# A change to a kernel

A Trainium2 kernel in Tile for eight cores. Each change is traced through the code before it is run; then its result is given, and at the end why.

## The kernel

This version passes the check below.

~~~python
import math
import concourse.bass as bass
import concourse.tile as tile
from concourse import mybir
F32 = mybir.dt.float32
BF16 = mybir.dt.bfloat16
I16 = mybir.dt.int16
I32 = mybir.dt.int32
ALU = mybir.AluOpType
ACTF = mybir.ActivationFunctionType
AX = mybir.AxisListType
N_CORES = 8
HEADS, HD, D = 16, 16, 256
OWN = 1024
NKT = 16
NPAIR = 8
LN2 = math.log(2.0)
QSCALE = 0.25 * 128.0 / LN2
EXP_SCALE = LN2 / 128.0
MARGIN = 70.0
SHIFTS = (0, 43, 85)
Y_BIAS = 16045.7606
D_KTS = (1, 4, 7, 10, 13)
GROUPS5 = (((0, 2), 1), ((3, 5), 4), ((6, 8), 7), ((9, 11), 10), ((12, 14, 15), 13))
def input_shard_spec():
    return {"L0_attn_x": (("core_a", "core_b"), None, None)}
def kernel(tc, ins, outs):
    nc = tc.nc
    out = outs[0]
    xf = ins["L0_attn_x"][:, :, :].flatten_outer_dims()
    pid = nc.sync.partition_id()
    cst = tc.alloc_tile_pool(name="cst", bufs=1)
    wrk = tc.alloc_tile_pool(name="wrk", bufs=3)
    pp = tc.alloc_tile_pool(name="pp", bufs=11)
    pd = tc.alloc_tile_pool(name="pd", bufs=4)
    ps_a = tc.alloc_tile_pool(name="ps_a", bufs=2, space=bass.MemoryType.PSUM)
    ps_d = tc.alloc_tile_pool(name="ps_d", bufs=3, space=bass.MemoryType.PSUM)
    ps_o = tc.alloc_tile_pool(name="ps_o", bufs=1, space=bass.MemoryType.PSUM)
    pools = [ps_o, ps_d, ps_a, pd, pp, wrk, cst]
    nc.scalar.preload_act_table_set("natural_log_exp_and_others")
    def misc_ps(shape, dtype=F32):
        return ps_d.tile(shape, dtype, tag="d", name="misc")
    def big_ps(shape):
        return ps_a.tile(shape, F32, tag="a", name="big")
    x_sb = cst.tile([128, 16, D], BF16, name="x_sb")
    own0 = nc.sync.snap((pid % 2) * OWN)
    oth0 = nc.sync.snap(OWN - (pid % 2) * OWN)
    for g in range(4):
        base = own0 if g < 2 else oth0
        rows = xf[bass.ds(base + (g % 2) * 512, 512), :]
        nc.sync.dma_start(
            out=x_sb[:, g * 4 : g * 4 + 4, :],
            in_=rows.rearrange("(t p) d -> p t d", p=128),
        )
    wraw = {}
    for nm in ("w_k", "w_q", "w_v", "w_o"):
        t = cst.tile([128, 2, D], BF16, name=nm)
        nc.scalar.dma_start(out=t[:], in_=ins["L0_attn_" + nm][:, :].rearrange("(c p) i -> p c i", p=128))
        wraw[nm] = t
    wf_raw = cst.tile([128, 2, D], BF16, name="wf_raw")
    nc.gpsimd.dma_start(out=wf_raw[:], in_=ins["L0_ffn_weight"][:, :].rearrange("(c p) i -> p c i", p=128))
    dw = cst.tile([128, 2, 8], BF16, name="dw")
    nc.gpsimd.dma_start(out=dw[:], in_=ins["L0_ffn_delta_w"][:, :].rearrange("(c p) i -> p c i", p=128))
    bias_sb = cst.tile([1, D], BF16, name="bias_sb")
    nc.gpsimd.dma_start(out=bias_sb[:], in_=ins["L0_ffn_bias"][:].rearrange("(a i) -> a i", a=1))
    da = cst.tile([128, 1], BF16, name="da")
    nc.gpsimd.dma_start(out=da[:], in_=ins["L0_ffn_delta_act"][:].rearrange("(a i) -> a i", a=1).to_broadcast([128, 1]))
    ones_f = cst.tile([128, 128], F32, name="ones_f")
    nc.vector.memset(ones_f[:], 1.0)
    id_f = cst.tile([128, 128], F32, name="id_f")
    nc.gpsimd.affine_select(out=id_f[:], in_=ones_f[:], compare_op=ALU.is_equal, fill=0.0, base=0,
                            pattern=[[-1, 128]], channel_multiplier=1)
    eps_t = cst.tile([128, 1], F32, name="eps_t")
    nc.vector.memset(eps_t[:], 1e-5)
    tiny_t = cst.tile([128, 1], F32, name="tiny_t")
    nc.vector.memset(tiny_t[:], 1e-18)
    ident = cst.tile([128, 128], BF16, name="ident")
    nc.vector.tensor_copy(ident[:], id_f[:])
    wqt = cst.tile([128, 2, HEADS, 32], BF16, name="wqt")
    wkt = cst.tile([128, 2, HEADS, 32], BF16, name="wkt")
    e_k = cst.tile([128, 64], BF16, name="e_k")
    ones512 = cst.tile([128, 512], BF16, name="ones512")
    v_sb = cst.tile([128, NKT, HEADS, 32], BF16, name="v_sb")
    cpl = cst.tile([128, 8, HEADS, 32], BF16, name="cpl")
    sel = cst.tile([128, 2, 17], BF16, name="sel")
    nc.gpsimd.memset(cpl[:], 0.0)
    def late_constants():
        nc.gpsimd.memset(wkt[:], 0.0)
        nc.gpsimd.memset(wqt[:], 0.0)
        nc.gpsimd.memset(e_k[:], 0.0)
        nc.gpsimd.memset(e_k[0:1, 16:17], 1.0)
        nc.gpsimd.memset(e_k[0:1, 48:49], 1.0)
        nc.gpsimd.memset(ones512[:], 1.0)
        nc.gpsimd.memset(v_sb[:, :, :, 16:32], 1.0)
        for j in range(2):
            nc.gpsimd.tensor_add(sel[:, j, :], ident[:, 32 * j : 32 * j + 17],
                                 ident[:, 64 + 32 * j : 64 + 32 * j + 17])
    mv = cst.tile([128, 16, 2], F32, name="mv")
    rstd = cst.tile([128, 16], F32, name="rstd")
    nbias = cst.tile([128, 16], F32, name="nbias")
    xt = cst.tile([128, 2, 2048], BF16, name="xt")
    def layernorm(g):
        for t in range(4 * g, 4 * g + 4):
            st = wrk.tile([128, 6], F32, tag="bn", name="st")
            nc.vector.bn_stats(st[:], x_sb[:, t, :])
            nc.vector.bn_aggr(mv[:, t, :], st[:])
        sl = slice(4 * g, 4 * g + 4)
        lnv = wrk.tile([128, 4], F32, tag="lnv", name="lnv")
        nc.scalar.activation(lnv[:], mv[:, sl, 1], ACTF.Ln, bias=eps_t[:])
        nc.scalar.activation(rstd[:, sl], lnv[:], ACTF.Exp, scale=-0.5)
        nc.vector.scalar_tensor_tensor(nbias[:, sl], mv[:, sl, 0], -1.0, rstd[:, sl], op0=ALU.mult, op1=ALU.mult)
        xn_bf = wrk.tile([128, 4, D], BF16, tag="xn", name="xn_bf", bufs=2)
        for t in range(4 * g, 4 * g + 4):
            eng = nc.vector if t % 4 < 2 else nc.gpsimd
            eng.tensor_scalar(xn_bf[:, t - 4 * g, :], x_sb[:, t, :], rstd[:, t : t + 1], nbias[:, t : t + 1],
                              op0=ALU.mult, op1=ALU.add)
        tp = misc_ps([128, 2, 512], BF16)
        for fc in range(2):
            for i in range(4):
                nc.tensor.transpose(tp[:, fc, i * 128 : (i + 1) * 128],
                                    xn_bf[:, i, fc * 128 : (fc + 1) * 128], ident[:])
        nc.scalar.copy(xt[:, :, g * 512 : (g + 1) * 512], tp[:])
    def transpose_w(src):
        tp = misc_ps([128, 2, D], BF16)
        for fc in range(2):
            for c in range(2):
                nc.tensor.transpose(tp[:, fc, c * 128 : (c + 1) * 128], src[:, c, fc * 128 : (fc + 1) * 128], ident[:])
        return tp
    def simple_t(nm):
        t = cst.tile([128, 2, D], BF16, name=nm + "t")
        nc.vector.tensor_copy(t[:], transpose_w(wraw[nm])[:])
        return t
    def pad_heads(dst, src):
        for fc in range(2):
            nc.gpsimd.tensor_copy(dst[:, fc, :, 0:16], src[:, fc, :].rearrange("p (h d) -> p h d", h=HEADS))
    wkf = simple_t("w_k")
    wqf = simple_t("w_q")
    k2 = cst.tile([128, 16, HEADS], F32, name="k2")
    q2 = cst.tile([128, 8, HEADS], F32, name="q2")
    def norms2(wt, t2, dst):
        ps = misc_ps([128, 2, D])
        for i in range(2):
            t = 2 * t2 + i
            for fc in range(2):
                nc.tensor.matmul(ps[:, i, :], lhsT=xt[:, fc, t * 128 : (t + 1) * 128], rhs=wt[:, fc, :],
                                 start=fc == 0, stop=fc == 1)
        sq = wrk.tile([128, 2, D], F32, tag="sq", name="sq")
        nc.scalar.activation(sq[:], ps[:], ACTF.Square)
        nc.vector.tensor_reduce(dst, sq[:].rearrange("p t (h d) -> p t h d", h=HEADS), axis=AX.X, op=ALU.add)
    for g in range(4):
        layernorm(g)
        for t2 in (2 * g, 2 * g + 1):
            norms2(wkf, t2, k2[:, 2 * t2 : 2 * t2 + 2, :])
            if g < 2:
                norms2(wqf, t2, q2[:, 2 * t2 : 2 * t2 + 2, :])
        if g == 0:
            late_constants()
            pad_heads(wkt, wkf)
            pad_heads(wqt, wqf)
    def shifts():
        kmx = cst.tile([128, HEADS], F32, name="kmx")
        nc.vector.tensor_reduce(kmx[:], k2[:].rearrange("p t h -> p h t"), axis=AX.X, op=ALU.max)
        tp = misc_ps([16, 128])
        nc.tensor.transpose(tp[:], kmx[:], id_f[:])
        km1 = cst.tile([16, 1], F32, name="km1")
        nc.vector.tensor_reduce(km1[:], tp[:], axis=AX.X, op=ALU.max)
        kd = cst.tile([16, 16], F32, name="kd")
        nc.vector.tensor_scalar_mul(kd[:], id_f[0:16, 0:16], km1[:])
        kb = misc_ps([128, 16])
        nc.tensor.matmul(kb[:], lhsT=ones_f[0:16, :], rhs=kd[:], start=True, stop=True)
        lnk = cst.tile([128, HEADS], F32, name="lnk")
        nc.scalar.activation(lnk[:], kb[:], ACTF.Ln, bias=tiny_t[:])
        lnq = cst.tile([128, 8, HEADS], F32, name="lnq")
        nc.scalar.activation(lnq[:], q2[:], ACTF.Ln, bias=tiny_t[:])
        nc.vector.tensor_add(lnq[:], lnq[:], lnk[:].unsqueeze(1).to_broadcast([128, 8, HEADS]))
        nc.scalar.activation(lnq[:], lnq[:], ACTF.Exp, scale=0.5)
        nc.vector.tensor_scalar(cpl[:, :, :, 16], lnq[:], -1.0, 4.0 * MARGIN, op0=ALU.mult, op1=ALU.add)
    qts, kts = [], []
    for p in range(NPAIR):
        qts.append(cst.tile([128, OWN], BF16, name=f"qt{p}"))
        kts.append(cst.tile([128, OWN], BF16, name=f"kt{p}"))
    xt_kt = xt[:].rearrange("p f (a b t) -> p f a b t", b=2, t=128)
    def proj_k(p):
        ps = big_ps([128, 2, 512])
        for m in range(2):
            for fc in range(2):
                for c in range(2):
                    nc.tensor.matmul(ps[64 * c : 64 * c + 64, m, :],
                                     lhsT=wkt[:, fc, 2 * p : 2 * p + 2, :].rearrange("p h d -> p (h d)"),
                                     rhs=xt_kt[:, fc, 4 * m : 4 * m + 4, c, :], start=fc == 0, stop=False)
            for c in range(2):
                nc.tensor.matmul(ps[64 * c : 64 * c + 64, m, :], lhsT=e_k[:], rhs=ones512[:], start=False, stop=True)
        nc.scalar.copy(kts[p][:], ps[:].rearrange("p a b -> p (a b)"))
    def proj_q(p, qb, eng):
        ps = misc_ps([128, 512])
        for fc in range(2):
            for c in range(2):
                o = ps[64 * c : 64 * c + 64, :]
                nc.tensor.matmul(o, lhsT=wqt[:, fc, 2 * p : 2 * p + 2, :].rearrange("p h d -> p (h d)"),
                                 rhs=xt[:, fc, qb * 512 : (qb + 1) * 512], start=fc == 0, stop=fc == 1)
            if fc == 1:
                continue
            for t in range(4):
                for c in range(2):
                    o = ps[64 * c : 64 * c + 64, :]
                    nc.tensor.matmul(o[:, t * 128 : (t + 1) * 128],
                                     lhsT=cpl[:, qb * 4 + t, 2 * p : 2 * p + 2, :].rearrange("p h d -> p (h d)"),
                                     rhs=ident[:], start=False, stop=False)
            yield
        dst = qts[p][:, qb * 512 : (qb + 1) * 512]
        if eng == "act":
            nc.scalar.mul(dst, ps[:], QSCALE)
        else:
            nc.vector.tensor_scalar_mul(dst, ps[:], QSCALE)
        yield
    def proj_v(k4):
        ps = big_ps([128, 4, D])
        for i in range(4):
            kt = 4 * k4 + i
            for fc in range(2):
                nc.tensor.matmul(ps[:, i, :], lhsT=xt[:, fc, kt * 128 : (kt + 1) * 128], rhs=wvt[:, fc, :],
                                 start=fc == 0, stop=fc == 1)
        src = ps[:].rearrange("p k (h d) -> p (k h) d", h=HEADS)
        dst = v_sb[:, 4 * k4 : 4 * k4 + 4, :, 0:16].rearrange("p k h d -> p (k h) d")
        nc.scalar.copy(dst, src)
    v_x = cst.tile([128, len(D_KTS), 2, HEADS, 32], BF16, name="v_x")
    def scaled_v(i):
        for z in range(2):
            nc.gpsimd.tensor_scalar(v_x[:, i, z, :, :], v_sb[:, D_KTS[i], :, :], 2.0 ** (-SHIFTS[z + 1] / 128.0), 0.0,
                                    op0=ALU.mult, op1=ALU.add)
    shifts()
    for _ in proj_q(0, 0, "dve"):
        pass
    proj_k(0)
    wvt = simple_t("w_v")
    for k in range(4):
        proj_v(k)
    for i in range(len(D_KTS)):
        scaled_v(i)
    for p in range(1, NPAIR):
        proj_k(p)
    wot = simple_t("w_o")
    def fp4_quant(xs, dst_q, n):
        mg = wrk.tile([128, n], I32, tag="mg", name="mg", bufs=1)
        nc.vector.tensor_single_scalar(mg[:], xs.bitcast(I32), 0x7F800000, op=ALU.bitwise_and)
        mgf = wrk.tile([128, n], F32, tag="mgf", name="mgf", bufs=1)
        nc.vector.tensor_scalar(mgf[:], mg[:].bitcast(F32), 1.0, 1.5 * 2.0**22, op0=ALU.max, op1=ALU.mult)
        nc.gpsimd.tensor_add(xs, xs, mgf[:])
        nc.gpsimd.tensor_sub(dst_q, xs, mgf[:])
        yield
        yield
    def block_scale(src3, nb, scale_out, inv_out, fac):
        am = wrk.tile([128, nb], F32, tag="am", name="am")
        nc.vector.tensor_reduce(am[:], src3, axis=AX.X, op=ALU.max, apply_absolute_value=True)
        nc.vector.tensor_scalar_max(am[:], am[:], 1e-30)
        ei = wrk.tile([128, nb], I32, tag="ei", name="ei")
        nc.vector.tensor_single_scalar(ei[:], am[:].bitcast(I32), 0x7F800000, op=ALU.bitwise_and)
        nc.vector.tensor_scalar_mul(scale_out, ei[:].bitcast(F32), 0.25)
        sf = wrk.tile([128, nb], F32, tag="sf", name="sf")
        if fac is None:
            nc.vector.tensor_copy(sf[:], scale_out)
        elif fac.shape[-1] == 1:
            nc.vector.tensor_scalar_mul(sf[:], scale_out, fac)
        else:
            nc.vector.tensor_mul(sf[:], scale_out, fac)
        nc.vector.reciprocal(inv_out, sf[:])
        return sf
    def exp2_tanh(dst, src, n):
        a = wrk.tile([128, n], F32, tag="et", name="et")
        nc.scalar.activation(a[:], src, ACTF.Exp, scale=8.0)
        nc.vector.tensor_scalar_add(a[:], a[:], 1.0)
        nc.vector.reciprocal(a[:], a[:])
        nc.vector.tensor_scalar(a[:], a[:], -LN2, 0.5 * LN2, op0=ALU.mult, op1=ALU.add)
        nc.scalar.activation(dst, a[:], ACTF.Exp)
    fac_a = cst.tile([128, 1], F32, name="fac_a")
    exp2_tanh(fac_a[:], da[:], 1)
    fac_w = cst.tile([128, 16], F32, name="fac_w")
    exp2_tanh(fac_w[:], dw[:].rearrange("p c b -> p (c b)"), 16)
    wfq = cst.tile([128, 2, D], BF16, name="wfq")
    wft = cst.tile([128, 2, D], BF16, name="wft")
    def ffn_weight():
        n = 2 * D
        w32 = wrk.tile([128, n], F32, tag="xs", name="w32", bufs=2)
        src3 = wf_raw[:].rearrange("p c (b k) -> p (c b) k", k=32)
        sc = wrk.tile([128, 16], F32, tag="sc", name="sc")
        inv = wrk.tile([128, 16], F32, tag="inv", name="inv")
        sf = block_scale(src3, 16, sc[:], inv[:], fac_w[:])
        nc.vector.tensor_scalar_mul(sf[:], sf[:], fac_a[:])
        w3 = w32[:].rearrange("p (b k) -> p b k", k=32)
        nc.gpsimd.tensor_mul(w3, src3, inv[:].unsqueeze(2).to_broadcast([128, 16, 32]))
        nc.gpsimd.tensor_scalar(w32[:], w32[:], 6.0, -6.0, op0=ALU.min, op1=ALU.max)
        yield
        yield
        yield
        q = wrk.tile([128, n], F32, tag="q", name="q", bufs=2)
        yield from fp4_quant(w32[:], q[:], n)
        nc.gpsimd.tensor_mul(wfq[:].rearrange("p c (b k) -> p (c b) k", k=32), q[:].rearrange("p (b k) -> p b k", k=32),
                             sf[:].unsqueeze(2).to_broadcast([128, 16, 32]))
        yield
        yield
        yield
        nc.vector.tensor_copy(wft[:], transpose_w(wfq)[:])
        yield
    xq_t = cst.tile([128, 2, OWN], BF16, name="xq_t")
    def ffn_act(t2):
        n = 2 * D
        xs = wrk.tile([128, n], F32, tag="xs", name="xs", bufs=2)
        for i in range(2):
            t = 2 * t2 + i
            nc.gpsimd.tensor_scalar(xs[:, i * D : (i + 1) * D], x_sb[:, t, :], rstd[:, t : t + 1], nbias[:, t : t + 1],
                                    op0=ALU.mult, op1=ALU.add)
        yield
        x3 = xs[:].rearrange("p (b k) -> p b k", k=32)
        sc = wrk.tile([128, 16], F32, tag="sc", name="sc")
        inv = wrk.tile([128, 16], F32, tag="inv", name="inv")
        block_scale(x3, 16, sc[:], inv[:], fac_a[:])
        nc.gpsimd.tensor_mul(x3, x3, inv[:].unsqueeze(2).to_broadcast([128, 16, 32]))
        nc.gpsimd.tensor_scalar(xs[:], xs[:], 6.0, -6.0, op0=ALU.min, op1=ALU.max)
        yield
        yield
        yield
        q = wrk.tile([128, n], F32, tag="q", name="q", bufs=2)
        yield from fp4_quant(xs[:], q[:], n)
        xq = wrk.tile([128, n], BF16, tag="xq", name="xq", bufs=2)
        nc.gpsimd.tensor_mul(xq[:].rearrange("p (b k) -> p b k", k=32), q[:].rearrange("p (b k) -> p b k", k=32),
                             sc[:].unsqueeze(2).to_broadcast([128, 16, 32]))
        yield
        yield
        tp = misc_ps([128, 2, D], BF16)
        for fc in range(2):
            for i in range(2):
                nc.tensor.transpose(tp[:, fc, i * 128 : (i + 1) * 128],
                                    xq[:, i * D + fc * 128 : i * D + (fc + 1) * 128], ident[:])
        nc.vector.tensor_copy(xq_t[:, :, t2 * D : (t2 + 1) * D], tp[:])
        yield
    recips = cst.tile([128, 16, 4, 2], F32, name="recips")
    lsum = cst.tile([128, 16, 4, 2], F32, name="lsum")
    attn = [cst.tile([128, 4, D], BF16, name=f"attn{qb}") for qb in range(2)]
    def qk(ps_ap, qb, p, kt, j):
        c, i = kt % 2, kt // 2
        r = slice(64 * c + 32 * j, 64 * c + 32 * j + 32)
        nc.tensor.matmul(ps_ap, lhsT=kts[p][r, i * 128 : (i + 1) * 128],
                         rhs=qts[p][r, qb * 512 : (qb + 1) * 512], start=True, stop=True)
    class Group:
        def __init__(self, qb, p, akts, dkt, first, last):
            self.qb, self.p, self.akts, self.dkt, self.first, self.last = qb, p, akts, dkt, first, last
            self.pa, self.pd = [], None
    groups = []
    for b in range(16):
        gl = GROUPS5
        for gi, (ak, dk) in enumerate(gl):
            groups.append(Group(b // NPAIR, b % NPAIR, ak, dk, gi == 0, gi == len(gl) - 1))
    steps = [(g, a) for g in range(len(groups)) for a in range(len(groups[g].akts))]
    a_ps, d_ps = {}, {}
    o_tiles = {}
    def emit_qk_a(s):
        g, a = steps[s]
        G = groups[g]
        t = ps_a.tile([128, 2, 512], F32, tag="a", name="s_a")
        a_ps[s] = t
        for j in range(2):
            qk(t[:, j, :], G.qb, G.p, G.akts[a], j)
        if a < 2:
            t = ps_d.tile([128, 512], F32, tag="d", name="s_d")
            d_ps[s] = t
            qk(t[:], G.qb, G.p, G.dkt, a)
    def emit_exp(s):
        g, a = steps[s]
        G = groups[g]
        pt = pp.tile([128, 2, 512], BF16, tag="p", name="pt")
        nc.scalar.activation(pt[:], a_ps.pop(s)[:], ACTF.Exp, scale=EXP_SCALE)
        blk = G.qb * NPAIR + G.p
        pv_queue.append((s + 1, blk, v_sb[:, G.akts[a]], pt[:]))
        if a < 2:
            if a == 0:
                G.pd = [pd.tile([128, 2, 512], I16, tag=f"y{z}", name=f"y{z}") for z in range(3)]
            y = G.pd
            nc.vector.tensor_scalar(y[0][:, a, :], d_ps.pop(s)[:], Y_BIAS, 0.0, op0=ALU.add, op1=ALU.max)
            if a == 1:
                nc.vector.tensor_single_scalar(y[1][:], y[0][:], SHIFTS[1], op=ALU.add)
                nc.gpsimd.tensor_scalar(y[2][:], y[0][:], 1.0, float(SHIFTS[2]), op0=ALU.mult, op1=ALU.add)
                d = D_KTS.index(G.dkt)
                for z, lag in enumerate((1, 2, 4)):
                    v = v_sb[:, G.dkt] if z == 0 else v_x[:, d, z - 1]
                    pv_queue.append((s + lag, blk, v, y[z][:].bitcast(BF16)))
    pv_queue = []
    pv_state = {"blk": 0, "done": 0}
    def emit_pv(s):
        blk = pv_state["blk"]
        qb, p = blk // NPAIR, blk % NPAIR
        total = NKT + 2 * len(D_KTS)
        ready = [x for x in pv_queue if x[0] <= s and x[1] == blk]
        n = min(len(ready) // 2 * 2, 4)
        if n < min(4, total - pv_state["done"]):
            return False
        if blk not in o_tiles:
            o_tiles[blk] = ps_o.tile([128, 512], F32, tag="o", name="o_acc")
        o = o_tiles[blk]
        for k, x in enumerate(ready[:n]):
            pv_queue.remove(x)
            c = k % 2
            for j in range(2):
                r = slice(32 * (2 * c + j), 32 * (2 * c + j) + 32)
                nc.tensor.matmul(o[r, :], lhsT=x[2][:, 2 * p + j, :], rhs=x[3][:, j, :],
                                 start=pv_state["done"] < 2, stop=pv_state["done"] >= total - 2)
            pv_state["done"] += 1
        if pv_state["done"] < total:
            return False
        pv_state["blk"], pv_state["done"] = blk + 1, 0
        return True
    def norm_copy(qb, p):
        o = o_tiles.pop(qb * NPAIR + p)
        osb = wrk.tile([128, 512], BF16, tag="osb", name="osb", bufs=2)
        nc.vector.tensor_copy(osb[:], o[:])
        return osb
    def norm_rest(qb, p, osb):
        nt = misc_ps([128, 4, 2, 17])
        for c in range(4):
            nc.tensor.matmul(nt[:, c, :, :].rearrange("p a b -> p (a b)"), lhsT=osb[:, c * 128 : (c + 1) * 128],
                             rhs=sel[:].rearrange("p a b -> p (a b)"), start=True, stop=True)
        rc = recips[:, qb * 8 + p, :, :]
        ls = lsum[:, qb * 8 + p, :, :]
        nc.vector.tensor_scalar_max(ls, nt[:, :, :, 16], 1e-36)
        nc.vector.reciprocal(rc, ls)
        nc.vector.tensor_mul(
            attn[qb][:, :, 2 * p * HD : (2 * p + 2) * HD].rearrange("p c (a b) -> p c a b", a=2),
            nt[:, :, :, 0:16], rc.unsqueeze(3).to_broadcast([128, 4, 2, 16]))
    every = [cst.tile([128, N_CORES, 4, D], BF16, name="every")] * 2
    mine = [cst.tile([128, 4, D], BF16, name=f"mine{qb}") for qb in range(2)]
    out_v = out[:, :, :].flatten_outer_dims().rearrange("(r q c p) d -> q p r c d", r=N_CORES, q=2, c=4, p=128)
    def out_tile(qb, c):
        tp = misc_ps([128, 2, 128], BF16)
        for fc in range(2):
            nc.tensor.transpose(tp[:, fc, :], attn[qb][:, c, fc * 128 : (fc + 1) * 128], ident[:])
        at = wrk.tile([128, 2, 128], BF16, tag="at", name="at")
        nc.vector.tensor_copy(at[:], tp[:])
        yield
        tok = slice((qb * 4 + c) * 128, (qb * 4 + c + 1) * 128)
        ps = misc_ps([128, D])
        for fc in range(2):
            nc.tensor.matmul(ps[:], lhsT=xq_t[:, fc, tok], rhs=wft[:, fc, :], start=fc == 0, stop=False)
        nc.tensor.matmul(ps[:], lhsT=ones512[0:1, 0:128], rhs=bias_sb[:], start=False, stop=False)
        for fc in range(2):
            nc.tensor.matmul(ps[:], lhsT=at[:, fc, :], rhs=wot[:, fc, :], start=False, stop=fc == 1)
        nc.vector.tensor_add(mine[qb][:, c, :], ps[:], x_sb[:, qb * 4 + c, :])
        yield
    def send(qb):
        with tc.collective(replica_groups=[list(range(N_CORES))], shared_outs=[every[qb][:]], sems=1) as cc:
            (recv,) = cc.sems
            inc = cc.remote_dma_broadcast_einops(
                every[qb][:].rearrange("p r c d -> p r (c d)"), mine[qb][:].rearrange("p c d -> p (c d)"),
                remote_sem=recv, repeat="R p f -> S p R f")
            cc.wait_inc(recv, inc, acquire=[every[qb][:]])
        for r in range(N_CORES):
            nc.sync.dma_start(out=out_v[qb][:, r, :, :], in_=every[qb][:, r, :, :])
    norm_done = [False]
    def side_work():
        yield from ffn_weight()
        for t2 in range(4):
            yield from ffn_act(t2)
        while not norm_done[0]:
            yield
        for c in range(4):
            yield from out_tile(0, c)
            yield
        send(0)
        while True:
            yield
    side = side_work()
    E = mybir.EngineType
    ns = len(steps)
    with tc.manual_schedule(engines={E.PE, E.Activation, E.DVE}):
        emit_qk_a(0)
        proj = None
        finished = None
        for s in range(ns + 8):
            if s + 1 < ns:
                emit_qk_a(s + 1)
            if s < ns:
                emit_exp(s)
            if finished is not None:
                blk, s0, osb = finished
                qb, p = blk // NPAIR, blk % NPAIR
                if s == s0 + 1:
                    finished = (blk, s0, norm_copy(qb, p))
                    continue
                if s == s0 + 3:
                    norm_rest(qb, p, osb)
                    norm_done[0] = blk >= NPAIR - 1
                    finished = None
            before = len(pv_queue)
            if emit_pv(s):
                finished = (pv_state["blk"] - 1, s, None)
            if s >= ns:
                continue
            g, a = steps[s]
            blk = groups[g].qb * NPAIR + groups[g].p
            if groups[g].first and a == 0 and blk < 15:
                proj = proj_q((blk + 1) % NPAIR, (blk + 1) // NPAIR, "dve")
            if proj is not None and len(pv_queue) == before:
                if next(proj, "end") == "end":
                    proj = None
            elif finished is None:
                next(side)
        assert not pv_queue and finished is None
        for c in range(4):
            for _ in out_tile(1, c):
                pass
    send(1)
    for pl in pools:
        pl.release()
~~~

## The check

Each version is built for the chip and then run in the instruction-level simulator with its race detector on. The run must end, and the outputs must be finite and agree with the reference within bounds. A version can fail by a data race, a semaphore race, a deadlock, NaN or inf, wrong values, a read of memory that it has not written, or a refusal by the build. The simulator fills memory that was never written with NaN and refuses most reads of bytes that still belong to an earlier tile. Tile gives a tile its slot at its first write; tiles of one tag take their slots in the order in which the code first writes them, while other ready work may be reordered; a deadlock over slots is found when the kernel is built. The race detector takes semaphore waits and drains, with what follows from them, as order. Queue order serves between TensorE's matmuls and transposes, except in the row-tile case below; on another engine it does not order a compute instruction's write after an earlier compute instruction's read, whatever the distance. It also counts as data races, when nothing orders them, two engines on one PSUM bank and 32-partition quadrant, reads included; two matmuls from different row tiles of one tiling mode into one bank and quadrant; and two Pool instructions in which different Q7 cores both read or both write the same 16 partitions, the cores being counted from each operand's start partition. A wait on an engine's compute instruction covers its earlier compute instructions. Most reads of SBUF or PSUM bytes last written under another tensor's name are refused, padding included.

## Change 1, to the kernel above

~~~diff
--- before.py
+++ after.py
@@ -58,24 +58,24 @@
         nc.scalar.dma_start(out=t[:], in_=ins["L0_attn_" + nm][:, :].rearrange("(c p) i -> p c i", p=128))
         wraw[nm] = t
     wf_raw = cst.tile([128, 2, D], BF16, name="wf_raw")
-    nc.gpsimd.dma_start(out=wf_raw[:], in_=ins["L0_ffn_weight"][:, :].rearrange("(c p) i -> p c i", p=128))
+    nc.sync.dma_start(out=wf_raw[:], in_=ins["L0_ffn_weight"][:, :].rearrange("(c p) i -> p c i", p=128))
     dw = cst.tile([128, 2, 8], BF16, name="dw")
-    nc.gpsimd.dma_start(out=dw[:], in_=ins["L0_ffn_delta_w"][:, :].rearrange("(c p) i -> p c i", p=128))
+    nc.sync.dma_start(out=dw[:], in_=ins["L0_ffn_delta_w"][:, :].rearrange("(c p) i -> p c i", p=128))
     bias_sb = cst.tile([1, D], BF16, name="bias_sb")
-    nc.gpsimd.dma_start(out=bias_sb[:], in_=ins["L0_ffn_bias"][:].rearrange("(a i) -> a i", a=1))
+    nc.sync.dma_start(out=bias_sb[:], in_=ins["L0_ffn_bias"][:].rearrange("(a i) -> a i", a=1))
     da = cst.tile([128, 1], BF16, name="da")
-    nc.gpsimd.dma_start(out=da[:], in_=ins["L0_ffn_delta_act"][:].rearrange("(a i) -> a i", a=1).to_broadcast([128, 1]))
+    nc.sync.dma_start(out=da[:], in_=ins["L0_ffn_delta_act"][:].rearrange("(a i) -> a i", a=1).to_broadcast([128, 1]))
     ones_f = cst.tile([128, 128], F32, name="ones_f")
     nc.vector.memset(ones_f[:], 1.0)
     id_f = cst.tile([128, 128], F32, name="id_f")
-    nc.gpsimd.affine_select(out=id_f[:], in_=ones_f[:], compare_op=ALU.is_equal, fill=0.0, base=0,
-                            pattern=[[-1, 128]], channel_multiplier=1)
+    ident = cst.tile([128, 128], BF16, name="ident")
+    for dst in (ident, id_f):
+        nc.gpsimd.affine_select(out=dst[:], in_=ones_f[:], compare_op=ALU.is_equal, fill=0.0, base=0,
+                                pattern=[[-1, 128]], channel_multiplier=1)
     eps_t = cst.tile([128, 1], F32, name="eps_t")
     nc.vector.memset(eps_t[:], 1e-5)
     tiny_t = cst.tile([128, 1], F32, name="tiny_t")
     nc.vector.memset(tiny_t[:], 1e-18)
-    ident = cst.tile([128, 128], BF16, name="ident")
-    nc.vector.tensor_copy(ident[:], id_f[:])
     wqt = cst.tile([128, 2, HEADS, 32], BF16, name="wqt")
     wkt = cst.tile([128, 2, HEADS, 32], BF16, name="wkt")
     e_k = cst.tile([128, 64], BF16, name="e_k")
@@ -120,21 +120,23 @@
                 nc.tensor.transpose(tp[:, fc, i * 128 : (i + 1) * 128],
                                     xn_bf[:, i, fc * 128 : (fc + 1) * 128], ident[:])
         nc.scalar.copy(xt[:, :, g * 512 : (g + 1) * 512], tp[:])
-    def transpose_w(src):
-        tp = misc_ps([128, 2, D], BF16)
+    def transpose_w(src, early=True):
+        tp = ps_o.tile([128, 2, D], BF16, tag="o", name="w_tp") if early else misc_ps([128, 2, D], BF16)
         for fc in range(2):
             for c in range(2):
                 nc.tensor.transpose(tp[:, fc, c * 128 : (c + 1) * 128], src[:, c, fc * 128 : (fc + 1) * 128], ident[:])
         return tp
     def simple_t(nm):
         t = cst.tile([128, 2, D], BF16, name=nm + "t")
-        nc.vector.tensor_copy(t[:], transpose_w(wraw[nm])[:])
+        nc.scalar.copy(t[:], transpose_w(wraw[nm])[:])
         return t
     def pad_heads(dst, src):
         for fc in range(2):
             nc.gpsimd.tensor_copy(dst[:, fc, :, 0:16], src[:, fc, :].rearrange("p (h d) -> p h d", h=HEADS))
     wkf = simple_t("w_k")
     wqf = simple_t("w_q")
+    wvt = simple_t("w_v")
+    wot = simple_t("w_o")
     k2 = cst.tile([128, 16, HEADS], F32, name="k2")
     q2 = cst.tile([128, 8, HEADS], F32, name="q2")
     def norms2(wt, t2, dst):
@@ -232,14 +234,12 @@
     for _ in proj_q(0, 0, "dve"):
         pass
     proj_k(0)
-    wvt = simple_t("w_v")
     for k in range(4):
         proj_v(k)
     for i in range(len(D_KTS)):
         scaled_v(i)
     for p in range(1, NPAIR):
         proj_k(p)
-    wot = simple_t("w_o")
     def fp4_quant(xs, dst_q, n):
         mg = wrk.tile([128, n], I32, tag="mg", name="mg", bufs=1)
         nc.vector.tensor_single_scalar(mg[:], xs.bitcast(I32), 0x7F800000, op=ALU.bitwise_and)
@@ -299,7 +299,7 @@
         yield
         yield
         yield
-        nc.vector.tensor_copy(wft[:], transpose_w(wfq)[:])
+        nc.vector.tensor_copy(wft[:], transpose_w(wfq, early=False)[:])
         yield
     xq_t = cst.tile([128, 2, OWN], BF16, name="xq_t")
     def ffn_act(t2):
~~~

### Trace

1. The hunks, in order.
- Hunk 1a: the loads of `wf_raw`, `dw`, `bias_sb` and `da` move from `nc.gpsimd` to `nc.sync`. Shapes are unchanged: [128,2,256], [128,2,8], [1,256], [128,1], all BF16.
- Hunk 1b: `ident` is allocated earlier and is written by a Pool `affine_select` from F32 `ones_f`, in a loop `for dst in (ident, id_f)`. The DVE copy from `id_f` goes.
- Hunk 2a: `transpose_w` gains `early=True`. Early calls use `ps_o`, tag `o`, with a [128,2,256] BF16 tile `w_tp`; otherwise `misc_ps`.
- Hunk 2b: the evacuation in `simple_t` goes from DVE to `nc.scalar.copy`.
- Hunk 2c and hunk 3: `wvt` and `wot` are made right after `wqf`, and their later lines go.
- Hunk 4: `transpose_w(wfq, early=False)` keeps the FFN weight on tag `d`.

2. The moved loads: may a hardware-generated DMA take them? The Trainium skill's DMA page ties casts and accumulation to the GpSimd queue, so a dtype change would be refused. The four tiles are BF16; the input dtypes are not printed, and `setup_float32` in the reference name raises the question. The unchanged lines load `x_sb` (BF16) on `nc.sync` and the four attention weights (BF16) on `nc.scalar`, both hardware queues, so those inputs are BF16 on arrival. The store of `every` (BF16) to `out` is on `nc.sync` too. No printed line gives the FFN inputs another dtype, but none states theirs; a small doubt remains.

3. Shapes of those loads. `da` reads one element with step 0 over 128 partitions; a source may repeat. Its destination names each partition once. `wf_raw` has 128 × 2 runs of 512 bytes and `dw` 128 × 2 runs of 16 bytes, far below 65,535 descriptors per engine. `bias_sb` is one row. None transposes. Consumers (`exp2_tanh`, `ffn_weight`, the bias matmul) receive their waits from Tile, as the other loads do. No semaphore is written by hand in these lines.

4. The two `affine_select` calls. Engine Pool; input SBUF F32, outputs SBUF BF16 and F32, so no PSUM operand. The pattern covers 128 columns and channel multiplier 1, so partition p keeps 1.0 at column p and fill 0.0 elsewhere; both values are exact in BF16. Is an output dtype differing from the input legal? The Trainium skill does not say for this instruction. The printed Pool code already mixes dtypes in other instructions (`tensor_scalar` from BF16 `x_sb` to F32 `xs`), which is no proof for `affine_select`. A little risk stays here.

5. Is there a Pool-to-Pool race? Both calls read `ones_f` and start at partition 0, so each core reads the same 16 partitions in both; no different cores meet. Outputs are different tiles. `ones_f` is filled by the DVE memset before. `late_constants` reads `ident[:, 32*j : 32*j+17]` and the slice at 64+32*j on Pool: columns vary, partitions do not, so each core reads its own partitions. The PE transposes read `ident` across engines, with a dependency on the Pool write. `id_f` is still written, for `shifts`. In Python, `ident` is bound before every use; `dst` leaks as a local but `pad_heads`, `norms2`, `proj_q` and `proj_v` have their own `dst`.

6. PSUM space. `ps_a`: 2 slots × 4096 bytes = 4 banks. `ps_d`: 3 banks. `ps_o`: one slot, the largest of `w_tp` (2·256·2 = 1024 bytes) and `o_acc` (2048 bytes), one bank. Total 8 banks, as before.

7. The single `o` slot: does it deadlock? First writes in code order are `w_tp` for w_k, w_q, w_v, w_o, then `o_acc` for block 0. Trip 1: four transposes write the slot, `nc.scalar.copy(t[:], ...)` reads it, and the tile is released. Trip 2 waits only for that copy. Trip 4 (w_o) needs `wraw["w_o"]`, whose DMA depends on nothing. The first `o_acc` write is in `emit_pv`, long after; it waits for the w_o copy, which itself waits on transposes and a load only. No copy waits on anything later, so there is no cycle. Inside the manual schedule, could `transpose_w` request `o` between `o_acc` blocks and stall PE while `norm_copy` is pending? Only `ffn_weight` calls it there, and it passes `early=False`; the tile comes from `d`, exactly as before. That suspicion closes on `transpose_w(wfq, early=False)`.

8. Stale bytes in the shared slot. The reader of `w_tp` takes `[:]`: fc 0..1 × c 0..1 × 128 columns = 512 BF16 columns, all written, on 128 partitions. Reader `norm_copy` takes `o[:]`: writes are `o[r, :]` with r starting at 0, 32, 64, 96 (c, j in 0..1), 32 rows each and 512 columns, all under `o_acc`. With `total = 16 + 10 = 26`, `done` 0 and 1 serve c = 0 and c = 1, so all four quadrants are written in the first call. No `w_tp` byte is read under the other name.

9. Written-bits after BF16 transposes in that bank. The first matmul of each quadrant has `start=pv_state["done"] < 2`: done = 0 covers quadrants 0 and 1, done = 1 covers 2 and 3. The Trainium skill's PSUM page has a first matmul clear the bits of the bank on the quadrants it writes, so whatever the transposes left does not matter. Later ones, done 2 to 25, accumulate.

10. Transpose layout and the ACT read. Pairs are aligned: unit step, 128 elements, each start a multiple of 256 bytes, so every element lands at its address. ScalarE may read PSUM at any dtype and writes BF16 into SBUF. PE writes and ACT reads of the bank are separated by the tile dependency and, for the next tile, by the release; the pair cannot overlap on the bank.

11. Moved definitions. `wvt` is read in `proj_v` and `wot` in `out_tile`, both called later. The names `w_vt` and `w_ot` are unchanged, and the `cst` tiles are the same set, so SBUF does not grow. `pad_heads` on Pool reads `wkf`, now written by ACT; the dependency follows the tile. The w_v transpose needs only `wraw["w_v"]` and `ident`, both written earlier.

12. Weighing. No fault follows from the printed lines. The riskiest new access is the `o` slot shared between `w_tp` and `o_acc`; it closes on the early copies finishing independently, on `early=False` for the one late call, and on the full `start` coverage of four quadrants. What remains open is a build refusal, over unseen FFN input dtypes or a BF16 `affine_select` output. The forecast is that the version passes.

Verdict before the run: it passes the check (chance of passing: 88 in 100).

### Result

The version passed the check.

## Why change 1 passed

A near version deadlocked:

~~~text
concourse.bass_interp.DeadlockException: Deadlock detected!
Tile w_tp_872 (needed by I-873, InstMatmult from kernel.py::127) is waiting for a slot of tag 'o' of pool 'ps_o' (bufs=1); all of that tag's slots are held by o_acc_721.
Tile xs_1662 (needed by I-1663, InstTensorScalarPtr from kernel.py::310) is waiting for a slot of tag 'xs' (without tag= or offset=, a tile's tag is its name) of pool 'wrk' (bufs=2); all of that tag's slots are held by xs_1283, xs_972.
If the tiles on a line above must be live at the same time, raise bufs= for their tag or give some of them another tag.
[cut]
~~~

From that version to this one:

~~~diff
--- before.py
+++ after.py
@@ -121,6 +121,6 @@
                                     xn_bf[:, i, fc * 128 : (fc + 1) * 128], ident[:])
         nc.scalar.copy(xt[:, :, g * 512 : (g + 1) * 512], tp[:])
-    def transpose_w(src):
-        tp = ps_o.tile([128, 2, D], BF16, tag="o", name="w_tp")
+    def transpose_w(src, early=True):
+        tp = ps_o.tile([128, 2, D], BF16, tag="o", name="w_tp") if early else misc_ps([128, 2, D], BF16)
         for fc in range(2):
             for c in range(2):
@@ -300,5 +300,5 @@
         yield
         yield
-        nc.vector.tensor_copy(wft[:], transpose_w(wfq)[:])
+        nc.vector.tensor_copy(wft[:], transpose_w(wfq, early=False)[:])
         yield
     xq_t = cst.tile([128, 2, OWN], BF16, name="xq_t")
~~~

The riskiest edit puts `w_tp` in the only slot of tag `o`, which `o_acc` also uses. The four early tiles are safe: `simple_t` runs before `tc.manual_schedule`, and each slot is freed by its `nc.scalar.copy`, which waits on nothing later.

The late call is the danger. `ffn_weight` runs through `next(side)` inside the manual schedule, and only under `elif finished is None`, so it can come while a block is still accumulating. Then `o_acc` holds the slot until `norm_copy`, which needs that block's remaining matmuls. In the near version the transposes of `wfq` also took tag `o`. PE, listed in `engines={E.PE, E.Activation, E.DVE}`, keeps code order, so those matmuls stand behind the transposes, which wait for the slot.

The message names this: `w_tp_872` for I-873 waits for `o`, held by `o_acc_721`. The message does not list the blocked matmuls, but the code shows the holder part way through its block: the transposes of `wfq` come with the ninth `next(side)`, at `s` = 11, when 24 of block 0's 26 matmul pairs have been issued. The `xs_1662` line is likely a consequence of the stall.

`early=False` sends the late tile to tag `d`, as before the change. The rule rests on the code and on Tile giving slots at first write in code order.

The trace in hindsight. Step 7 decided it: the early slots free themselves, and the late call is kept off `o` by `early=False`. Its question about a stall "while `norm_copy` is pending" misses the dangerous moment, since `elif finished is None` keeps side work out of that interval; the closing line is still the right one. Recounted: 4 + 3 + 1 banks make 8, 512 columns fill `w_tp`, and 16 + 10 gives 26 matmul pairs. The doubts of steps 2 and 4, which rested on unprinted input dtypes and on an `affine_select` output type, are settled for the build and simulator only; a chip was not run.

To carry over. When a helper's tile moves to a one-slot PSUM tag that an accumulator also uses, check every call of the helper, above all one issued in a fixed PE order between the accumulator's first matmul and its evacuation.
